# A change to a kernel

A Trainium2 kernel in raw Bass. Each change is traced through the code before it is run; then its result is given, and at the end why.

## The inputs

The reference program's inputs, by name, type and shape:

~~~text
x: float32 [4, 512, 256]
cond_1024: float32 [4, 256]
L0_cond_adaln_mamba_w: float32 [256, 768]
L0_cond_adaln_mamba_b: float32 [768]
L0_cond_adaln_mlp_w: float32 [256, 768]
L0_cond_adaln_mlp_b: float32 [768]
L0_cond_mlp_w1: float32 [256, 512]
L0_cond_mlp_w2: float32 [256, 512]
L0_cond_mlp_w3: float32 [512, 256]
L0_cond_fwd_in_w: float32 [256, 1024]
L0_cond_fwd_xproj_w: float32 [512, 640]
L0_cond_fwd_dt_bias: float32 [512]
L0_cond_fwd_A_log: float32 [512, 64]
L0_cond_fwd_D: float32 [512]
L0_cond_fwd_out_w: float32 [512, 256]
L0_cond_bwd_in_w: float32 [256, 1024]
L0_cond_bwd_xproj_w: float32 [512, 640]
L0_cond_bwd_dt_bias: float32 [512]
L0_cond_bwd_A_log: float32 [512, 64]
L0_cond_bwd_D: float32 [512]
L0_cond_bwd_out_w: float32 [512, 256]
L1_cond_mat_qkv_w: float32 [768, 256]
L1_cond_q_bias: float32 [256]
L1_cond_v_bias: float32 [256]
L1_cond_scale_mul: float32 [1, 16, 1, 1]
L1_cond_proj_w: float32 [256, 256]
L1_cond_proj_b: float32 [256]
L1_cond_ada_w: float32 [1536, 256]
L1_cond_ada_b: float32 [1536]
L1_cond_fc1_w: float32 [1024, 256]
L1_cond_fc1_b: float32 [1024]
L1_cond_fc2_w: float32 [256, 1024]
L1_cond_fc2_b: float32 [256]
~~~

## The kernel

This version passes the check below. Parts that the changes do not touch are left out, as marked.

~~~python
from contextlib import ExitStack
import concourse.bass as bass
from concourse import mybir
F32 = mybir.dt.float32
BF16 = mybir.dt.bfloat16
ALU = mybir.AluOpType
ACT = mybir.ActivationFunctionType
AX = mybir.AxisListType
P = 128
B = 4
L = 512
D = 256
DI = 512
NS = 64
HID = 512
FF = 1024
H = 16
HD = D // H
TT = L // P
KD = D // P
KI = DI // P
KH = HID // P
KF = FF // P
LANE = 32
HG = P // LANE
NG = H // HG
STEPS = TT * NG
UNITS = TT * H
LEAD = 22
S_BANKS = 3
T_BANKS = 3
PAIR = 2
PAIRS = KI // PAIR
ROWS = 4
TURNS = NS // ROWS
HALF = ROWS // 2
SLOTS = 2
CREDIT = SLOTS * PAIRS
WEIGH_CREDIT = HALF * PAIRS + 1
EPS_MAMBA = 1e-5
EPS_LN = 1e-6
EPS_NORM = 1e-12
MAX_SCALE_MUL = 4.605170185988092
SHIFT, SCALE = 0, 1
GATE_MAMBA, GATE_MLP, GAMMA1, GAMMA2 = range(4)
Q_BIAS, V_BIAS, PROJ_B, FC2_B = range(4)
INPUTS = {
# ... lines 48 to 55 left out
    "dt_b": [P, 2, KI],
    "a_log": [P, 2, KI, NS],
    "d_skip": [P, 2, KI],
    "out_w": [P, 2, KI, D],
    "w12": [P, 2, KD, HID],
    "w3": [P, KH, D],
    "qkv_w": [P, KD, 3 * D],
    "row_b": [4, D],
    "scale_mul": [1, H],
    "proj_w": [P, NG, D],
    "fc1_w": [P, KD, FF],
    "fc1_b": [P, KF],
    "fc2_w": [P, KF, D],
}
def build(nc, inp, out):
    ctx = ExitStack()
    with ctx:
        def sb(name, shape, dtype=F32):
            return ctx.enter_context(nc.sbuf_tensor(name, shape, dtype))
        def sem(name):
            return ctx.enter_context(nc.semaphore(name))
        ident = sb("ident", [P, P])
# ... lines 78 to 81 left out
        gate = sb("gate", [P, B, 4, D])
# ... lines 83 to 92 left out
        d_skip = sb("d_skip", [P, 2, KI])
        d_diag = sb("d_diag", [P, 2, KI, P])
        out_w = sb("out_w", [P, 2, KI, D])
        w3 = sb("w3", [P, KH, D])
        qkv_w = sb("qkv_w", [P, KD, 3 * D])
        row_b = sb("row_b", [P, 4, D])
        scale_mul = sb("scale_mul", [P, H])
        scale_cap = sb("scale_cap", [P, H])
        q_scale = sb("q_scale", [P, H])
        proj_w = sb("proj_w", [P, NG, D])
        fc1_b = sb("fc1_b", [P, KF])
        fc2_w = sb("fc2_w", [P, KF, D])
        x_in = sb("x_in", [P, TT, D])
        x_ssm = sb("x_ssm", [P, TT, D])
        x_mlp = sb("x_mlp", [P, TT, D])
        x_att = x_ssm
        x_out = x_mlp
        stats = sb("stats", [P, TT, 6])
        mean_var = sb("mean_var", [P, TT, 2])
# ... lines 112 to 115 left out
        h_t = sb("h_t", [P, KD, L])
# ... lines 117 to 127 left out
        c_spill = nc.dram_tensor("c_spill", [2 * B, TURNS, 2, HALF * L], F32).ap()
        state = states[:, 0:KI, :]
        log_part = state
        y_tok = y_gated[:, :, :, :].rearrange("p a k l -> p a (k l)").rearrange("p a (t c) -> p a t c", c=DI)
        y_chan = states[:, :, :].rearrange("p (a k) l -> p a k l", a=2)
        inflow_tok = [x[:].rearrange("p k l -> p (k l)").rearrange("p (t c) -> p t c", c=DI) for x in (xs, dtx)]
        mod_w = y_gated[:, :, :, :].rearrange("p a k l -> p (a k l)").rearrange("p (k i w d) -> p k i w d", k=KD, i=4, w=2)
        gate_w = log_part[:, :, :].rearrange("p k l -> p (k l)").rearrange("p (k g d) -> p k g d", k=KD, g=4)
        gate_b = c_rows[:, 0, :, :].rearrange("p a (g d) -> p (a g) d", d=D)
        b_tok = sb("b_tok", [P, TT, NS])
        gated = x_norm
        head_sum = sb("head_sum", [P, P])
        qk = xs[:, :, :]
        qk_sq = state[:, :, :]
        v_ones = silu_z[:].rearrange("p k (h e) -> p k h e", e=LANE)
        qk_pad = scan_in[:, :, :].rearrange("p r l -> p (r l)").rearrange("p (t g c) -> p t g c", t=TT, g=2 * NG)
        norm_sq = sb("norm_sq", [P, TT, 2 * H])
        norm = sb("norm", [P, TT, 2 * H])
        norm_max = sb("norm_max", [P, TT, 2 * H])
        norm_inv = sb("norm_inv", [P, TT, 2 * H])
        q_t = dt[:, :, :]
        k_t = dtx[:, :, :]
        probs_t = [y_gated[:, i // KI, i % KI, :] for i in range(2 * KI)] + [states[:, KI + i, :] for i in range(KI)]
        o_lanes = dtx_tok
        sum_inv = h_t
        biased = dt[:, 0:2, :].rearrange("p r l -> p (r l)").rearrange("p (t d) -> p t d", d=D)
        silu_a = log_part[:, :, :]
        ab = xs[:, :, :]
        gelu_h = y_gated[:, :, :, :].rearrange("p a k l -> p (a k) l")
        turned_pairs = [ctx.enter_context(nc.psum_tensor(f"turned{h}", [P, PAIR, L], F32)) for h in range(PAIRS)]
        banks = [turned_pairs[k // PAIR][:, k % PAIR, :] for k in range(KI)]
        banks += [ctx.enter_context(nc.psum_tensor(f"bank{i}", [P, 512], F32))[:] for i in range(KI, 8)]
        first_loaded = sem("first_loaded")
        ssm_loaded = sem("ssm_loaded")
# ... lines 162 to 220 left out
        res_mm = sem("res_mm")
        res_biased = sem("res_biased")
        res_gated = sem("res_gated")
# ... lines 224 to 238 left out
        qk_t_ready = sem("qk_t_ready")
        scores_mm = sem("scores_mm")
        neg_ready = sem("neg_ready")
        q_max_turned = sem("q_max_turned")
        q_max_ready = sem("q_max_ready")
        scores_t_mm = sem("scores_t_mm")
        probs_t_ready = sem("probs_t_ready")
        pv_mm = sem("pv_mm")
        lanes_ready = sem("lanes_ready")
        sums_spread = sem("sums_spread")
        sum_inv_ready = sem("sum_inv_ready")
        o_ready = sem("o_ready")
        pads_zero = sem("pads_zero")
        head_sum_ready = sem("head_sum_ready")
        fc1_mm = sem("fc1_mm")
        fc1_ready = sem("fc1_ready")
        FIRST = ["cond", "mod_w", "mod_b", "gate_w", "gate_b"]
        SSM = ["dt_b", "a_log", "d_skip", "out_w"]
        REST = ["w3", "qkv_w", "row_b", "scale_mul", "proj_w", "fc1_b", "fc2_w"]
        home = dict(cond=cond[:], mod_w=mod_w, mod_b=mod_b[:], gate_w=gate_w, gate_b=gate_b, in_w0=in_w0[:], in_w1=in_w0[:], xproj_w0=xproj_w0[:],
                    xproj_w1=xproj_w0[:],                    dt_b=dt_b[:], a_log=a_log[:], d_skip=d_skip[:], out_w=out_w[:], w12=w12, w3=w3[:], qkv_w=qkv_w[:],
                    row_b=row_b[:], scale_mul=scale_mul[:], proj_w=proj_w[:], fc1_w=fc1_w[:], fc1_b=fc1_b[:], fc2_w=fc2_w[:])
        ROW_INPUTS = ("gate_b", "row_b", "scale_mul")
        def load(eng, name, signal):
            if name[-1] in "01":
                src = inp[name[:-1]][int(name[-1])]
            else:
                src = inp[name].partition_broadcast(P) if name in ROW_INPUTS else inp[name]
            if name == "scale_mul":
                src = inp[name][0, :].partition_broadcast(P)
            eng.dma_start(home[name], src).then_inc(signal, 16)
        def slot_pair(ring, j, h):
            at = (j % SLOTS) * KI + h * PAIR
            return ring[:, at:at + PAIR, :]
        def flat(pair, time):
            return pair.rearrange("p k l -> p (k l)")[:, time]
        RES = 4
# ... lines 276 to 280 left out
        def _(sp):
            sp.sem_inc(out_stored, 16)
            for name in FIRST:
                load(sp, name, first_loaded)
            sp.dma_start(x_in[:], x_rows[0]).then_inc(x_loaded, 16)
            load(sp, "in_w0", in0_loaded)
            load(sp, "xproj_w0", xproj0_loaded)
            for name in SSM:
                load(sp, name, ssm_loaded)
            for name in REST:
                load(sp, name, rest_loaded)
            def spread_rows(n):
                with sp.Fori(0, TURNS) as m:
                    for half in range(2):
                        row = n * NS + m * ROWS + half * HALF
                        sp.wait_ge(weighed, (row - HALF) * PAIRS + WEIGH_CREDIT)
                        sp.dma_start(c_rows[:, half, :, :].rearrange("p j l -> p (j l)"),
                                     c_spill[n, bass.ds(m, 1), half, :].partition_broadcast(P)).then_inc(c_loaded[half], 16)
            def spill(n):
                sp.wait_ge(c_t_ready, n + 1)
                sp.dma_start(c_spill[bass.ds(n, 1)].rearrange("a m h (j l) -> (a m h j) l", l=L), c_t[:]).then_inc(c_spilled, 16)
                sp.wait_ge(c_spilled, (n + 1) * 16)
            def turns(b, last):
                spill(b * 2)
                sp.wait_ge(b_tok_mm, b * 2 + 1)
                load(sp, "in_w1", in0_loaded)
                load(sp, "xproj_w1", xproj0_loaded)
                spread_rows(b * 2)
                spill(b * 2 + 1)
                sp.wait_ge(b_tok_mm, b * 2 + 2)
                load(sp, "w12", w12_loaded)
                sp.dma_start(fc1_w[:], inp["fc1_w"]).then_inc(fc1_loaded, 16)
                spread_rows(b * 2 + 1)
                if not last:
                    sp.wait_ge(res_ready, (b * RES + 1) * 2)
                    sp.dma_start(x_in[:], x_rows[b + 1]).then_inc(x_loaded, 16)
                    sp.wait_ge(mlp_mm, (b + 1) * 2 * KH)
                    load(sp, "xproj_w0", xproj0_loaded)
                    sp.wait_ge(fc1_mm, (b + 1) * KF)
                    load(sp, "in_w0", in0_loaded)
                sp.wait_ge(res_ready, (b * RES + RES) * 2)
                sp.dma_start(out_rows[b], x_out[:]).then_inc(out_stored, 16)
            with sp.Fori(0, B - 1) as b:
                turns(b, False)
            turns(B - 1, True)
            sp.wait_ge(out_stored, 16 * (B + 1))
        @block.gpsimd
        def _(pool):
            pool.memset(ident[:], 0.0).then_inc(ident_zero, 1)
            pool.wait_ge(ident_zero, 1)
            pool.affine_select(out=ident[:], in_=ident[:], compare_op=ALU.not_equal, fill=1.0, base=0,
                               pattern=[[-1, P]], channel_multiplier=1).then_inc(ident_ready, 1)
            pool.wait_ge(ident_ready, 1)
            pool.wait_ge(ssm_loaded, 16 * len(SSM))
            for d in range(2):
                for k in range(KI):
                    pool.tensor_scalar(d_diag[:, d, k, :], ident[:], d_skip[:, d, k:k + 1], None,
                                       ALU.mult).then_inc(diag_ready, 1)
            for i in range(HG):
                lane = i * LANE + HD
                pool.tensor_copy(head_sum[:, i * LANE:(i + 1) * LANE],
                                 ident[:, lane:lane + 1].to_broadcast([P, LANE])).then_inc(head_sum_ready, 1)
            pool.sem_inc(weighed, WEIGH_CREDIT)
            with pool.Fori(0, B) as b:
                for d in range(2):
                    n = b * 2 + d
                    for k in range(KI):
                        pool.wait_ge(dt_ready, n * KI + k + 1)
                        pool.tensor_tensor(dtx[:, k, :], dt[:, k, :], xs[:, k, :], ALU.mult).then_inc(dtx_ready, 1)
                    pool.wait_ge(dtx_ready, (n + 1) * KI)
                    pool.sem_inc(wait_over, 1)
                    with pool.Fori(0, TURNS) as m:
                        for j in range(ROWS):
                            row = n * NS + m * ROWS + j
                            pool.wait_ge(c_loaded[j // HALF], (n * TURNS + m + 1) * 16)
                            c_row = c_rows[:, j // HALF, j % HALF, :].unsqueeze(1).to_broadcast([P, PAIR, L])
                            for h in range(PAIRS):
                                pair = slot_pair(states, j, h)
                                pool.wait_ge(scanned, row * PAIRS + h + 1 + CREDIT)
                                pool.tensor_tensor(pair, pair, c_row, ALU.mult).then_inc(weighed, 1)
                pool.wait_ge(y_ready, (b + 1) * 2 * TT)
                pool.sem_inc(wait_over, 1)
                pool.memset(qk_pad[:], 0.0).then_inc(pads_zero, 1)
                pool.wait_ge(pads_zero, b + 1)
                pool.sem_inc(wait_over, 1)
                key_lanes = qk_pad[:, :, NG:2 * NG, :].rearrange("p t g (h e) -> p t (g h) e", e=LANE)
                pool.memset(key_lanes[:, :, :, HD:HD + 1], -1.0).then_inc(pads_ready, 1)
                pool.memset(v_ones[:], 1.0).then_inc(ones_ready, 1)
                for t in range(TT):
                    pool.wait_ge(qk_ready, b * TT + t + 1)
                    pool.tensor_tensor(qk_sq[:, t, :], qk[:, t, :], qk[:, t, :], ALU.mult).then_inc(sq_ready, 1)
                for g in range(NG - 1):
                    pool.wait_ge(lanes_ready, b * NG + g + 1)
                    pool.wait_ge(sum_inv_ready, b * NG + g + 1)
                    pool.tensor_tensor(o_lanes[:, g, :], o_lanes[:, g, :], sum_inv[:, g % 2, :],
                                       ALU.mult).then_inc(o_ready, 1)
        @block.scalar
        def _(act):
            act.wait_ge(first_loaded, 16 * len(FIRST))
            act.activation(silu_cond[:], cond[:], ACT.Silu).then_inc(cond_ready, 1)
            act.wait_ge(ssm_loaded, 16 * len(SSM))
            act.activation(a_exp[:], a_log[:], ACT.Exp).then_inc(a_exp_done, 1)
            act.wait_ge(cap_ready, 1)
            act.activation(q_scale[:], scale_cap[:], ACT.Exp).then_inc(q_scale_ready, 1)
            def ln(b, i):
                n = b * 4 + i
                act.wait_ge(ln_var, n + 1)
                act.activation(std[:], var_eps[:], ACT.Sqrt).then_inc(ln_std, 1)
                act.wait_ge(ln_turned, n + 1)
                act.activation(h_t[:, 1, :], banks[1], ACT.Identity, bias=mod[:, i, SHIFT, 1, bass.ds(b, 1)],
                               scale=mod[:, i, SCALE, 1, bass.ds(b, 1)]).then_inc(ln_ready, 1)
# ... lines 392 to 396 left out
            with act.Fori(0, B) as b:
                ln(b, 0)
                for d in range(2):
# ... lines 400 to 405 left out
                    for k in range(KI):
                        at = n * KI + k + 1
                        act.wait_ge(dt_relu, at)
                        act.activation(log_part[:, k, :], banks[k], ACT.Abs,
                                       bias=dt_b[:, d, k:k + 1]).then_inc(dt_abs, 1)
                        act.wait_ge(dt_abs, at)
                        act.activation(log_part[:, k, :], log_part[:, k, :], ACT.Exp, scale=-1.0).then_inc(dt_exp, 1)
                        act.wait_ge(dt_exp, at)
                        act.activation(log_part[:, k, :], log_part[:, k, :], ACT.Ln, bias=1.0).then_inc(dt_log, 1)
                    act.wait_ge(b_tok_mm, n + 1)
                    act.activation(b_tok[:].rearrange("p t s -> p (t s)"), banks[KI + 1][:, 0:TT * NS],
                                   ACT.Copy).then_inc(b_tok_ready, 1)
                    for t in range(TT):
                        act.wait_ge(dtx_turned, n * TT + t + 1)
                        act.activation(dtx_tok[:, t, :], banks[t], ACT.Copy).then_inc(dtx_tok_ready, 1)
                    act.wait_ge(b_tok_ready, n + 1)
                    act.wait_ge(dtx_tok_ready, (n + 1) * TT)
# ... lines 423 to 437 left out
                for k in range(KI):
                    act.wait_ge(y_turned, b * 2 * KI + k + 1)
                    act.activation(y_chan[:, 0, k, :], banks[k], ACT.Copy).then_inc(y_chan_act, 1)
                for k in range(KI // 2):
                    act.wait_ge(y_turned, b * 2 * KI + KI + k + 1)
                    act.activation(y_chan[:, 1, k, :], banks[KI + k], ACT.Copy).then_inc(y_chan_act, 1)
                ln(b, 1)
                for m in range(KH):
# ... lines 446 to 450 left out
                for i in range(0, 2 * NG, 2):
                    act.wait_ge(qk_turned, b * 2 * NG + i + 1)
                    to = q_t[:, i, :] if i < NG else k_t[:, i - NG, :]
                    act.activation(to, banks[i], ACT.Copy).then_inc(qk_t_ready, 1)
                def q_max(g):
                    act.wait_ge(q_max_turned, b * NG + g + 1)
                    act.activation(q_t[:, g, :], banks[6], ACT.Copy).then_inc(q_max_ready, 1)
                def lanes(g):
                    act.wait_ge(pv_mm, (b * NG + g + 1) * TT)
                    act.activation(o_lanes[:, g, :], banks[7], ACT.Copy).then_inc(lanes_ready, 1)
                q_max(0)
                for v in range(UNITS):
                    g, at = v // STEPS, v % STEPS
                    act.wait_ge(scores_t_mm, b * UNITS + v + 1)
                    if v >= len(probs_t):
                        act.wait_ge(pv_mm, b * NG * TT + (v - len(probs_t)) // HG + 1)
                    act.activation(probs_t[v % len(probs_t)], banks[S_BANKS + v % T_BANKS], ACT.Exp,
                                   scale=-1.0).then_inc(probs_t_ready, 1)
                    if g and at == HG:
                        lanes(g - 1)
                    if g + 1 < NG and at == STEPS - 3:
                        q_max(g + 1)
                lanes(NG - 1)
                ln(b, 3)
                for m in range(KF):
                    act.wait_ge(fc1_mm, b * KF + m + 1)
                    act.activation(gelu_h[:, m, :], banks[m], ACT.Gelu, bias=fc1_b[:, m:m + 1]).then_inc(fc1_ready, 1)
        @block.tensor
        def _(pe):
            pe.wait_ge(ident_ready, 1)
            pe.wait_ge(first_loaded, 16 * len(FIRST))
            pe.wait_ge(cond_ready, 1)
            pe.sem_inc(inflow_turned, CREDIT)
# ... lines 484 to 498 left out
                        pe.wait_ge(gate_ready, u - 3)
                    for kc in range(KD):
                        last = pe.matmul(banks[1 + u % 4][:, 0:D], c[:, kc, b:b + 1].to_broadcast([P, P]),
                                         gate_w[:, kc, g, :], start=(kc == 0), stop=(kc == KD - 1))
                    last.then_inc(gate_mm, 1)
            pe.wait_ge(gate_ready, 4 * B)
            pe.wait_ge(mod_ready, 2)
            pe.wait_ge(ssm_loaded, 16 * len(SSM))
            pe.wait_ge(diag_ready, 2 * KI)
            pe.wait_ge(head_sum_ready, HG)
            def ln(b, i):
                n = b * 4 + i
                for t in range(TT):
                    pe.wait_ge(ln_norm, n * TT + t + 1)
                    for f in range(KD):
                        last = pe.transpose(banks[f][:, t * P:(t + 1) * P], x_norm[:, t, f * P:(f + 1) * P], ident[:])
                last.then_inc(ln_turned, 1)
                pe.wait_ge(ln_ready, (n + 1) * KD)
            def turn_inflow(n, m, j, h):
                row = n * NS + m * ROWS + j
                pe.wait_ge(inflow_tok_ready, row + 1)
                pe.wait_ge(scanned, (row - 1) * PAIRS + h + 1 + CREDIT)
                for k in range(h * PAIR, (h + 1) * PAIR):
                    for t in range(TT):
                        last = pe.transpose(banks[k][:, t * P:(t + 1) * P], inflow_tok[j % SLOTS][:, t, k * P:(k + 1) * P],
                                            ident[:])
                last.then_inc(inflow_turned, 1)
            def sum_up(n, m, j, h):
                row = n * NS + m * ROWS + j
                pe.wait_ge(weighed, row * PAIRS + h + 1 + WEIGH_CREDIT)
                for k in range(h * PAIR, (h + 1) * PAIR):
                    for t in range(TT):
                        last = pe.matmul(banks[KI + t][:, k * P:(k + 1) * P], states[:, (j % SLOTS) * KI + k, t * P:(t + 1) * P],
                                         ident[:], is_transpose=True, start=False, stop=True, skip_group_check=True)
                last.then_inc(summed, 1)
            def row_step(n, m, j, first=False, last=False):
                if not last:
                    turn_inflow(n, m + (j + 1) // ROWS, (j + 1) % ROWS, 0)
                if not first:
                    sum_up(n, m + (j - 1) // ROWS, (j - 1) % ROWS, 1)
                if not last:
                    turn_inflow(n, m + (j + 1) // ROWS, (j + 1) % ROWS, 1)
                sum_up(n, m, j, 0)
            def residual_rows(lhs, rhs, steps):
                for t in range(TT):
                    for c in range(steps):
                        last = pe.matmul(banks[t // 2][:, (t % 2) * D:(t % 2 + 1) * D], lhs(c, t), rhs(c),
                                         start=(c == 0), stop=(c == steps - 1))
                    if t % 2:
                        last.then_inc(res_mm, 1)
            with pe.Fori(0, B) as b:
                ln(b, 0)
# ... lines 551 to 612 left out
                for d in range(2):
                    for k in range(KI):
# ... lines 615 to 619 left out
                        for t in range(TT):
                            last = pe.matmul(banks[t][:, 0:D], y_chan[:, d, k, t * P:(t + 1) * P], out_w[:, d, k, :],
                                             start=(d == 0 and k == 0), stop=(d == 1 and k == KI - 1))
                            if d == 1 and k == KI - 1 and t % 2:
                                last.then_inc(res_mm, 1)
                ln(b, 1)
                pe.wait_ge(rest_loaded, 16 * len(REST))
# ... lines 627 to 651 left out
                def scores(u):
                    t, g, i = u % STEPS // HG, u // STEPS, u % HG
                    if u >= S_BANKS:
                        pe.wait_ge(neg_ready, b * UNITS + u - S_BANKS + 1)
                    a = slice(i * LANE, (i + 1) * LANE)
                    pe.matmul(banks[u % S_BANKS], q_t[a, g, t * P:(t + 1) * P], k_t[a, g, :], start=True,
                              stop=True).then_inc(scores_mm, 1)
                def turn_q_max(g):
                    pe.wait_ge(neg_ready, b * UNITS + (g + 1) * STEPS)
                    if g >= 2:
                        pe.wait_ge(sum_inv_ready, b * NG + g - 1)
                    for t in range(TT):
                        last = pe.transpose(banks[6][:, t * P:(t + 1) * P], qk_pad[:, t, g, :], ident[:])
                    last.then_inc(q_max_turned, 1)
                def scores_t(v):
                    g, kt, i = v // STEPS, v % STEPS // HG, v % HG
                    if v % STEPS == 0:
                        pe.wait_ge(q_max_ready, b * NG + g + 1)
                    if v >= T_BANKS:
                        pe.wait_ge(probs_t_ready, b * UNITS + v - T_BANKS + 1)
                    a = slice(i * LANE, (i + 1) * LANE)
                    pe.matmul(banks[S_BANKS + v % T_BANKS], k_t[a, g, kt * P:(kt + 1) * P], q_t[a, g, :], start=True,
                              stop=True).then_inc(scores_t_mm, 1)
                def weigh(g, kt):
                    v = g * STEPS + kt * HG
                    pe.wait_ge(probs_t_ready, b * UNITS + v + HG)
                    if g and kt == 0:
                        pe.wait_ge(lanes_ready, b * NG + g)
                    for i in range(HG):
                        last = pe.matmul(banks[7][i * LANE:(i + 1) * LANE, :], v_ones[:, kt, g * HG + i, :],
                                         probs_t[(v + i) % len(probs_t)], start=(kt == 0),
                                         stop=(kt == TT - 1), tile_position=(0, i * LANE))
                    last.then_inc(pv_mm, 1)
                def spread_sums(g):
                    pe.wait_ge(lanes_ready, b * NG + g + 1)
                    pe.matmul(banks[6], head_sum[:], o_lanes[:, g, :], start=True, stop=True).then_inc(sums_spread, 1)
                for u in range(LEAD):
                    scores(u)
                    if u == STEPS + S_BANKS - 1:
                        turn_q_max(0)
                for v in range(UNITS):
                    if v + LEAD < UNITS:
                        scores(v + LEAD)
                    scores_t(v)
                    g, at = v // STEPS, v % STEPS
                    if v >= 2 * HG - 1 and v % HG == HG - 1:
                        weigh((v - HG) // STEPS, (v - HG) % STEPS // HG)
                    if g and at == STEPS // 2:
                        spread_sums(g - 1)
                    if g + 1 < NG and at == STEPS - 3:
                        turn_q_max(g + 1)
                weigh(NG - 1, TT - 1)
                pe.wait_ge(neg_ready, (b + 1) * UNITS)
                for g in range(NG):
                    if g == NG - 1:
                        spread_sums(g)
                    pe.wait_ge(o_ready, b * NG + g + 1)
                    for t in range(TT):
                        last = pe.matmul(banks[t][:, 0:D], o_lanes[:, g, t * P:(t + 1) * P], proj_w[:, g, :],
                                         start=(g == 0), stop=(g == NG - 1))
                        if g == NG - 1 and t % 2:
                            last.then_inc(res_mm, 1)
                ln(b, 3)
                pe.wait_ge(fc1_loaded, 16 * (b + 1))
                for m in range(KF):
                    for kc in range(KD):
                        last = pe.matmul(banks[m], fc1_w[:, kc, m * P:(m + 1) * P], h_t[:, kc, :],
                                         start=(kc == 0), stop=(kc == KD - 1))
                    last.then_inc(fc1_mm, 1)
                pe.wait_ge(fc1_ready, (b + 1) * KF)
                residual_rows(lambda c, t: gelu_h[:, c, t * P:(t + 1) * P], lambda c: fc2_w[:, c, :], KF)
        @block.vector
        def _(dve):
            dve.wait_ge(first_loaded, 16 * len(FIRST))
            dve.wait_ge(mod_mm, 1)
            dve.tensor_tensor(mod[:].rearrange("p i w f b -> p (i w f) b"),
                              banks[0][:, 0:16 * B].rearrange("p (g b) -> p g b", b=B),
                              mod_b[:].rearrange("p i w f -> p (i w f)").unsqueeze(2).to_broadcast([P, 16, B]),
                              ALU.add).then_inc(mod_sum, 1)
            dve.wait_ge(mod_sum, 1)
            one_plus = mod[:, :, SCALE, :, :].rearrange("p i f b -> p i (f b)")
            dve.tensor_scalar(one_plus, one_plus, 1.0, None, ALU.add).then_inc(mod_ready, 2)
            for b in range(B):
                for g in range(4):
                    u = b * 4 + g
                    dve.wait_ge(gate_mm, u + 1)
                    dve.tensor_tensor(gate[:, b, g, :], banks[1 + u % 4][:, 0:D], gate_b[:, g, :],
                                      ALU.add).then_inc(gate_ready, 1)
            dve.wait_ge(a_exp_done, 1)
            dve.tensor_scalar(a_neg[:], a_exp[:], -1.0, None, ALU.mult).then_inc(a_ready, 1)
            dve.wait_ge(rest_loaded, 16 * len(REST))
            dve.tensor_scalar(scale_cap[:], scale_mul[:], MAX_SCALE_MUL, None, ALU.min).then_inc(cap_ready, 1)
# ... lines 744 to 747 left out
            def ln(b, i, x, eps):
                n = b * 4 + i
                for t in range(TT if i == 0 else 0):
                    dve.bn_stats(stats[:, t, :], x[:, t, :]).then_inc(ln_stat, 1)
                dve.wait_ge(ln_stat, (n + 1) * TT)
                dve.sem_inc(wait_over, 1)
                for t in range(TT):
                    dve.bn_aggr(mean_var[:, t, :], stats[:, t, :]).then_inc(ln_aggr, 1)
                dve.wait_ge(ln_aggr, (n + 1) * TT)
                dve.tensor_scalar(var_eps[:], mean_var[:, :, 1], eps, None, ALU.add).then_inc(ln_var, 1)
                dve.wait_ge(ln_std, n + 1)
                dve.reciprocal(rstd[:], std[:]).then_inc(ln_rstd, 1)
                dve.wait_ge(ln_rstd, n + 1)
                for t in range(TT):
                    dve.tensor_scalar(x_norm[:, t, :], x[:, t, :], mean_var[:, t, 0:1], rstd[:, t:t + 1],
                                      ALU.subtract, ALU.mult).then_inc(ln_norm, 1)
                dve.wait_ge(ln_turned, n + 1)
                dve.tensor_scalar(h_t[:, 0, :], banks[0], mod[:, i, SCALE, 0, bass.ds(b, 1)], mod[:, i, SHIFT, 0, bass.ds(b, 1)],
                                  ALU.mult, ALU.add).then_inc(ln_ready, 1)
            def add_up(b, i, n, tiles):
                dve.wait_ge(res_gated, n + 1)
                dve.tensor_tensor(x_of[i + 1][:, tiles, :], x_of[i][:, tiles, :], gated[:, tiles, :],
                                  ALU.add).then_inc(res_ready, 1)
                if i + 1 < RES:
                    dve.wait_ge(res_ready, n + 1)
                    for t in range(tiles.start, tiles.stop):
                        dve.bn_stats(stats[:, t, :], x_of[i + 1][:, t, :]).then_inc(ln_stat, 1)
            def residual(b, i, g, bias=None):
                for p in range(2):
                    n = (b * RES + i) * 2 + p
                    tiles = slice(2 * p, 2 * p + 2)
                    dve.wait_ge(res_mm, n + 1)
                    if i == 0:
                        for t in range(2 * p, 2 * p + 2):
                            last = dve.tensor_tensor(gated[:, t, :], banks[t][:, 0:D], gate[:, b, g, :], ALU.mult)
                        last.then_inc(res_gated, 1)
                        add_up(b, i, n, tiles)
                        continue
                    if i == 2:
                        for t in range(2 * p, 2 * p + 2):
                            last = dve.tensor_tensor(biased[:, t, :], banks[t][:, 0:D], row_b[:, bias, :], ALU.add)
                        last.then_inc(res_biased, 1)
                        dve.wait_ge(res_biased, b * 4 + p + 1)
                        dve.tensor_tensor(gated[:, tiles, :], biased[:, tiles, :],
                                          gate[:, b, g, :].unsqueeze(1).to_broadcast([P, 2, D]), ALU.mult).then_inc(res_gated, 1)
                        add_up(b, i, n, tiles)
                        continue
                    src = banks[p].rearrange("p (t d) -> p t d", d=D)
                    if bias is not None:
                        dve.tensor_tensor(biased[:, tiles, :], src, row_b[:, bias:bias + 1, :].to_broadcast([P, 2, D]),
                                          ALU.add).then_inc(res_biased, 1)
                        dve.wait_ge(res_biased, b * 4 + (2 if i == 3 else 0) + p + 1)
                        src = biased[:, tiles, :]
                    dve.tensor_tensor(gated[:, tiles, :], src, gate[:, b, g, :].unsqueeze(1).to_broadcast([P, 2, D]),
                                      ALU.mult).then_inc(res_gated, 1)
                    add_up(b, i, n, tiles)
            def add_log(n, k):
                dve.wait_ge(dt_relu, n * KI + k + 1)
                dve.wait_ge(dt_log, n * KI + k + 1)
                dve.tensor_tensor(dt[:, k, :], dt[:, k, :], log_part[:, k, :], ALU.add).then_inc(dt_ready, 1)
            with dve.Fori(0, B) as b:
                dve.wait_ge(x_loaded, (b + 1) * 16)
                ln(b, 0, x_in, EPS_MAMBA)
                for d in range(2):
# ... lines 812 to 817 left out
                    for k in range(KI):
                        dve.wait_ge(xproj_mm, at + k + 1)
                        dve.tensor_scalar(dt[:, k, :], banks[k], dt_b[:, d, k:k + 1], 0.0,
                                          ALU.add, ALU.max).then_inc(dt_relu, 1)
                        if k:
                            add_log(n, k - 1)
# ... lines 824 to 828 left out
                    with dve.Fori(0, TURNS) as m:
                        for j in range(ROWS):
                            row = n * NS + m * ROWS + j
                            for h in range(PAIRS):
# ... lines 833 to 835 left out
                                dve.tensor_tensor_scan(flat(slot_pair(states, j, h), time), flat(slot_pair(decay, j, h), time),
                                                       flat(turned_pairs[h][:], time), 0.0, ALU.mult, ALU.add).then_inc(scanned, 1)
                    dve.wait_ge(summed, (n + 1) * NS * PAIRS + CREDIT)
                    for t in range(TT):
                        dve.tensor_tensor(y_tok[:, d, t, :], banks[KI + t], silu_z[:, t, :], ALU.mult).then_inc(y_ready, 1)
                for k in range(KI // 2, KI):
                    dve.wait_ge(y_turned, b * 2 * KI + KI + k + 1)
# ... lines 843 to 846 left out
                for m in range(KH):
                    dve.wait_ge(mlp_silu, b * KH + m + 1)
                    dve.wait_ge(mlp_mm, (b * KH + m + 1) * 2)
                    dve.tensor_tensor(ab[:, m, :], banks[4 + m], silu_a[:, m, :], ALU.mult).then_inc(mlp_ready, 1)
                residual(b, 1, GATE_MLP)
                ln(b, 2, x_mlp, EPS_LN)
                dve.wait_ge(ones_ready, b + 1)
                def sum_squares(t):
                    dve.wait_ge(sq_ready, b * TT + t + 1)
                    dve.tensor_reduce(norm_sq[:, t, :], qk_sq[:, t, :].rearrange("p (h e) -> p h e", e=HD), AX.X,
                                      ALU.add).then_inc(norm_sq_ready, 1)
                for t in range(TT):
                    dve.wait_ge(qkv_mm, b * TT + t + 1)
                    dve.tensor_tensor(qk[:, t, 0:D], banks[t][:, 0:D], row_b[:, Q_BIAS, :], ALU.add)
                    dve.tensor_copy(qk[:, t, D:2 * D], banks[t][:, D:2 * D]).then_inc(qk_ready, 1)
                    dve.tensor_tensor(v_ones[:, t, :, 0:HD], banks[4 + t][:, 0:D].rearrange("p (h e) -> p h e", e=HD),
                                      row_b[:, V_BIAS, :].rearrange("p (h e) -> p h e", e=HD),
                                      ALU.add).then_inc(v_ready, 1)
                    if t:
                        sum_squares(t - 1)
# ... lines 867 to 869 left out
                dve.wait_ge(norm_max_ready, b + 1)
                dve.reciprocal(norm_inv[:], norm_max[:]).then_inc(norm_inv_ready, 1)
                dve.wait_ge(norm_inv_ready, b + 1)
                dve.tensor_tensor(norm_inv[:, :, 0:H], norm_inv[:, :, 0:H],
                                  q_scale[:].unsqueeze(1).to_broadcast([P, TT, H]), ALU.mult).then_inc(q_inv_ready, 1)
                dve.tensor_scalar(norm_inv[:, :, H:2 * H], norm_inv[:, :, H:2 * H], -1.0, None,
                                  ALU.mult).then_inc(q_inv_ready, 1)
                dve.wait_ge(q_inv_ready, (b + 1) * 2)
                dve.wait_ge(pads_ready, b + 1)
                for t in range(TT):
                    pad = qk_pad[:, t, :, :].rearrange("p g (h e) -> p (g h) e", e=LANE)
                    dve.tensor_tensor(pad[:, :, 0:HD], qk[:, t, :].rearrange("p (h e) -> p h e", e=HD),
                                      norm_inv[:, t, :].unsqueeze(2).to_broadcast([P, 2 * H, HD]),
                                      ALU.mult).then_inc(qk_unit, 1)
                for i in range(1, 2 * NG, 2):
                    dve.wait_ge(qk_turned, b * 2 * NG + i + 1)
                    to = q_t[:, i, :] if i < NG else k_t[:, i - NG, :]
                    dve.tensor_copy(to, banks[i]).then_inc(qk_t_ready, 1)
                def least(u):
                    t, g, i = u % STEPS // HG, u // STEPS, u % HG
                    dve.wait_ge(scores_mm, b * UNITS + u + 1)
                    lane = i * LANE + HD
                    dve.tensor_reduce(qk_pad[:, t, g, lane:lane + 1], banks[u % S_BANKS], AX.X,
                                      ALU.min).then_inc(neg_ready, 1)
                def invert(g):
                    dve.wait_ge(sums_spread, b * NG + g + 1)
                    if g >= 2:
                        dve.wait_ge(o_ready, b * NG + g - 1)
                    dve.reciprocal(sum_inv[:, g % 2, :], banks[6]).then_inc(sum_inv_ready, 1)
                for u in range(UNITS):
                    least(u)
                    if u >= LEAD and (u - LEAD) // STEPS and (u - LEAD) % STEPS == STEPS // 2:
                        invert((u - LEAD) // STEPS - 1)
                for g in range(2, NG):
                    invert(g)
                dve.wait_ge(lanes_ready, (b + 1) * NG)
                dve.wait_ge(sum_inv_ready, (b + 1) * NG)
                dve.tensor_tensor(o_lanes[:, NG - 1, :], o_lanes[:, NG - 1, :], sum_inv[:, (NG - 1) % 2, :],
                                  ALU.mult).then_inc(o_ready, 1)
                residual(b, 2, GAMMA1, PROJ_B)
                ln(b, 3, x_att, EPS_LN)
                residual(b, 3, GAMMA2, FC2_B)
def kernel(**inputs):
    import numpy as np
    import concourse.bacc as bacc
    from concourse.bass_utils import run_bass_kernel_spmd
    a = {k: np.asarray(v) for k, v in inputs.items()}
    def cut(w):
        return w.reshape(-1, P, *w.shape[1:]).swapaxes(0, 1)
    def in_lanes(w):
        padded = np.zeros((NG, HG, LANE, D), np.float32)
        padded[:, :, 0:HD, :] = w.reshape(NG, HG, HD, D)
        return padded.reshape(NG, P, D).swapaxes(0, 1)
    mamba_w, mlp_w, ada_w = a["L0_cond_adaln_mamba_w"], a["L0_cond_adaln_mlp_w"], a["L1_cond_ada_w"].T
    mamba_b, mlp_b, ada_b = a["L0_cond_adaln_mamba_b"], a["L0_cond_adaln_mlp_b"], a["L1_cond_ada_b"]
    def col(w, i):
        return w[..., i * D:(i + 1) * D]
    pairs_w = [(col(mamba_w, 0), col(mamba_w, 1)), (col(mlp_w, 0), col(mlp_w, 1)),
               (col(ada_w, 4), col(ada_w, 2)), (col(ada_w, 5), col(ada_w, 3))]
    pairs_b = [(col(mamba_b, 0), col(mamba_b, 1)), (col(mlp_b, 0), col(mlp_b, 1)),
               (col(ada_b, 4), col(ada_b, 2)), (col(ada_b, 5), col(ada_b, 3))]
    gates_w = [col(mamba_w, 2), col(mlp_w, 2), col(ada_w, 0), col(ada_w, 1)]
    gates_b = [col(mamba_b, 2), col(mlp_b, 2), col(ada_b, 0), col(ada_b, 1)]
    def both(name):
        return np.stack([cut(a[f"L0_cond_{d}_{name}"]) for d in ("fwd", "bwd")], 1)
    laid = {
# ... lines 936 to 943 left out
        "dt_b": both("dt_bias"),
        "a_log": both("A_log"),
        "d_skip": both("D"),
        "out_w": both("out_w"),
        "w12": np.stack([cut(a["L0_cond_mlp_w1"]), cut(a["L0_cond_mlp_w2"])], 1),
        "w3": cut(a["L0_cond_mlp_w3"]),
        "qkv_w": cut(a["L1_cond_mat_qkv_w"].T),
        "row_b": np.stack([a[f"L1_cond_{v}"] for v in ("q_bias", "v_bias", "proj_b", "fc2_b")], 0),
        "scale_mul": a["L1_cond_scale_mul"].reshape(1, H),
        "proj_w": in_lanes(a["L1_cond_proj_w"].T),
        "fc1_w": cut(a["L1_cond_fc1_w"].T),
        "fc1_b": cut(a["L1_cond_fc1_b"]),
        "fc2_w": cut(a["L1_cond_fc2_w"].T),
    }
    nc = bacc.Bacc("TRN2", target_bir_lowering=False, num_devices=1)
    arrays, aps = {}, {}
    for name, shape in INPUTS.items():
        arrays[f"in_{name}"] = np.ascontiguousarray(laid[name]).reshape(shape)
        aps[name] = nc.dram_tensor(f"in_{name}", shape, F32, kind="ExternalInput").ap()
    out = nc.dram_tensor("out", [B, L, D], F32, kind="ExternalOutput").ap()
# ... lines 964 to 967 left out
~~~

## The check

Each version is built for the chip and then run in the instruction-level simulator with its race detector on. The run must end, and the outputs must be finite and agree with the reference within bounds. A version can fail by a data race, a semaphore race, a deadlock, NaN or inf, wrong values, a read of memory that it has not written, or a refusal by the build. The simulator fills memory that was never written with NaN and refuses most reads of bytes that still belong to an earlier tile.

## Change 1, to the kernel above

~~~diff
--- before.py
+++ after.py
@@ -62,7 +62,7 @@
     "qkv_w": [P, KD, 3 * D],
     "row_b": [4, D],
     "scale_mul": [1, H],
-    "proj_w": [P, NG, D],
+    "proj_w": [P, KD, D],
     "fc1_w": [P, KD, FF],
     "fc1_b": [P, KF],
     "fc2_w": [P, KF, D],
@@ -99,7 +99,7 @@
         scale_mul = sb("scale_mul", [P, H])
         scale_cap = sb("scale_cap", [P, H])
         q_scale = sb("q_scale", [P, H])
-        proj_w = sb("proj_w", [P, NG, D])
+        proj_w = sb("proj_w", [P, KD, D])
         fc1_b = sb("fc1_b", [P, KF])
         fc2_w = sb("fc2_w", [P, KF, D])
         x_in = sb("x_in", [P, TT, D])
@@ -136,7 +136,6 @@
         gate_b = c_rows[:, 0, :, :].rearrange("p a (g d) -> p (a g) d", d=D)
         b_tok = sb("b_tok", [P, TT, NS])
         gated = x_norm
-        head_sum = sb("head_sum", [P, P])
         qk = xs[:, :, :]
         qk_sq = state[:, :, :]
         v_ones = silu_z[:].rearrange("p k (h e) -> p k h e", e=LANE)
@@ -149,7 +148,9 @@
         k_t = dtx[:, :, :]
         probs_t = [y_gated[:, i // KI, i % KI, :] for i in range(2 * KI)] + [states[:, KI + i, :] for i in range(KI)]
         o_lanes = dtx_tok
-        sum_inv = h_t
+        sum_inv = sb("sum_inv", [P, 2, TT, HG])
+        o_rows = state[:, 0:2, :].rearrange("p r l -> p (r l)").rearrange("p (t d) -> p t d", d=D)
+        o_t = state[:, 2:2 + KD, :]
         biased = dt[:, 0:2, :].rearrange("p r l -> p (r l)").rearrange("p (t d) -> p t d", d=D)
         silu_a = log_part[:, :, :]
         ab = xs[:, :, :]
@@ -245,11 +246,12 @@
         probs_t_ready = sem("probs_t_ready")
         pv_mm = sem("pv_mm")
         lanes_ready = sem("lanes_ready")
-        sums_spread = sem("sums_spread")
+        lanes_turned = sem("lanes_turned")
         sum_inv_ready = sem("sum_inv_ready")
         o_ready = sem("o_ready")
+        o_turned = sem("o_turned")
+        o_t_ready = sem("o_t_ready")
         pads_zero = sem("pads_zero")
-        head_sum_ready = sem("head_sum_ready")
         fc1_mm = sem("fc1_mm")
         fc1_ready = sem("fc1_ready")
         FIRST = ["cond", "mod_w", "mod_b", "gate_w", "gate_b"]
@@ -336,10 +338,6 @@
                 for k in range(KI):
                     pool.tensor_scalar(d_diag[:, d, k, :], ident[:], d_skip[:, d, k:k + 1], None,
                                        ALU.mult).then_inc(diag_ready, 1)
-            for i in range(HG):
-                lane = i * LANE + HD
-                pool.tensor_copy(head_sum[:, i * LANE:(i + 1) * LANE],
-                                 ident[:, lane:lane + 1].to_broadcast([P, LANE])).then_inc(head_sum_ready, 1)
             pool.sem_inc(weighed, WEIGH_CREDIT)
             with pool.Fori(0, B) as b:
                 for d in range(2):
@@ -369,11 +367,6 @@
                 for t in range(TT):
                     pool.wait_ge(qk_ready, b * TT + t + 1)
                     pool.tensor_tensor(qk_sq[:, t, :], qk[:, t, :], qk[:, t, :], ALU.mult).then_inc(sq_ready, 1)
-                for g in range(NG - 1):
-                    pool.wait_ge(lanes_ready, b * NG + g + 1)
-                    pool.wait_ge(sum_inv_ready, b * NG + g + 1)
-                    pool.tensor_tensor(o_lanes[:, g, :], o_lanes[:, g, :], sum_inv[:, g % 2, :],
-                                       ALU.mult).then_inc(o_ready, 1)
         @block.scalar
         def _(act):
             act.wait_ge(first_loaded, 16 * len(FIRST))
@@ -471,6 +464,8 @@
                     if g + 1 < NG and at == STEPS - 3:
                         q_max(g + 1)
                 lanes(NG - 1)
+                act.wait_ge(o_turned, b + 1)
+                act.activation(o_t[:, 1, :], banks[1], ACT.Copy).then_inc(o_t_ready, 1)
                 ln(b, 3)
                 for m in range(KF):
                     act.wait_ge(fc1_mm, b * KF + m + 1)
@@ -505,7 +500,6 @@
             pe.wait_ge(mod_ready, 2)
             pe.wait_ge(ssm_loaded, 16 * len(SSM))
             pe.wait_ge(diag_ready, 2 * KI)
-            pe.wait_ge(head_sum_ready, HG)
             def ln(b, i):
                 n = b * 4 + i
                 for t in range(TT):
@@ -659,7 +653,7 @@
                 def turn_q_max(g):
                     pe.wait_ge(neg_ready, b * UNITS + (g + 1) * STEPS)
                     if g >= 2:
-                        pe.wait_ge(sum_inv_ready, b * NG + g - 1)
+                        pe.wait_ge(o_ready, b * NG + g - 1)
                     for t in range(TT):
                         last = pe.transpose(banks[6][:, t * P:(t + 1) * P], qk_pad[:, t, g, :], ident[:])
                     last.then_inc(q_max_turned, 1)
@@ -682,9 +676,11 @@
                                          probs_t[(v + i) % len(probs_t)], start=(kt == 0),
                                          stop=(kt == TT - 1), tile_position=(0, i * LANE))
                     last.then_inc(pv_mm, 1)
-                def spread_sums(g):
+                def turn_lanes(g):
                     pe.wait_ge(lanes_ready, b * NG + g + 1)
-                    pe.matmul(banks[6], head_sum[:], o_lanes[:, g, :], start=True, stop=True).then_inc(sums_spread, 1)
+                    for t in range(TT):
+                        last = pe.transpose(banks[6][:, t * P:(t + 1) * P], o_lanes[:, g, t * P:(t + 1) * P], ident[:])
+                    last.then_inc(lanes_turned, 1)
                 for u in range(LEAD):
                     scores(u)
                     if u == STEPS + S_BANKS - 1:
@@ -697,20 +693,18 @@
                     if v >= 2 * HG - 1 and v % HG == HG - 1:
                         weigh((v - HG) // STEPS, (v - HG) % STEPS // HG)
                     if g and at == STEPS // 2:
-                        spread_sums(g - 1)
+                        turn_lanes(g - 1)
                     if g + 1 < NG and at == STEPS - 3:
                         turn_q_max(g + 1)
                 weigh(NG - 1, TT - 1)
-                pe.wait_ge(neg_ready, (b + 1) * UNITS)
-                for g in range(NG):
-                    if g == NG - 1:
-                        spread_sums(g)
-                    pe.wait_ge(o_ready, b * NG + g + 1)
-                    for t in range(TT):
-                        last = pe.matmul(banks[t][:, 0:D], o_lanes[:, g, t * P:(t + 1) * P], proj_w[:, g, :],
-                                         start=(g == 0), stop=(g == NG - 1))
-                        if g == NG - 1 and t % 2:
-                            last.then_inc(res_mm, 1)
+                turn_lanes(NG - 1)
+                pe.wait_ge(o_ready, (b + 1) * NG)
+                for t in range(TT):
+                    for f in range(KD):
+                        last = pe.transpose(banks[f][:, t * P:(t + 1) * P], o_rows[:, t, f * P:(f + 1) * P], ident[:])
+                last.then_inc(o_turned, 1)
+                pe.wait_ge(o_t_ready, (b + 1) * KD)
+                residual_rows(lambda c, t: o_t[:, c, t * P:(t + 1) * P], lambda c: proj_w[:, c, :], KD)
                 ln(b, 3)
                 pe.wait_ge(fc1_loaded, 16 * (b + 1))
                 for m in range(KF):
@@ -783,15 +777,6 @@
                         last.then_inc(res_gated, 1)
                         add_up(b, i, n, tiles)
                         continue
-                    if i == 2:
-                        for t in range(2 * p, 2 * p + 2):
-                            last = dve.tensor_tensor(biased[:, t, :], banks[t][:, 0:D], row_b[:, bias, :], ALU.add)
-                        last.then_inc(res_biased, 1)
-                        dve.wait_ge(res_biased, b * 4 + p + 1)
-                        dve.tensor_tensor(gated[:, tiles, :], biased[:, tiles, :],
-                                          gate[:, b, g, :].unsqueeze(1).to_broadcast([P, 2, D]), ALU.mult).then_inc(res_gated, 1)
-                        add_up(b, i, n, tiles)
-                        continue
                     src = banks[p].rearrange("p (t d) -> p t d", d=D)
                     if bias is not None:
                         dve.tensor_tensor(biased[:, tiles, :], src, row_b[:, bias:bias + 1, :].to_broadcast([P, 2, D]),
@@ -891,21 +876,22 @@
                     lane = i * LANE + HD
                     dve.tensor_reduce(qk_pad[:, t, g, lane:lane + 1], banks[u % S_BANKS], AX.X,
                                       ALU.min).then_inc(neg_ready, 1)
-                def invert(g):
-                    dve.wait_ge(sums_spread, b * NG + g + 1)
-                    if g >= 2:
-                        dve.wait_ge(o_ready, b * NG + g - 1)
-                    dve.reciprocal(sum_inv[:, g % 2, :], banks[6]).then_inc(sum_inv_ready, 1)
+                def divide(g):
+                    o = banks[6].rearrange("p (t i e) -> p t i e", t=TT, e=LANE)
+                    dve.wait_ge(lanes_turned, b * NG + g + 1)
+                    dve.reciprocal(sum_inv[:, g % 2, :, :], o[:, :, :, HD]).then_inc(sum_inv_ready, 1)
+                    dve.wait_ge(sum_inv_ready, b * NG + g + 1)
+                    dve.tensor_tensor(o_rows[:, :, g * HG * HD:(g + 1) * HG * HD].rearrange("p t (i e) -> p t i e", e=HD),
+                                      o[:, :, :, 0:HD], sum_inv[:, g % 2, :, :].unsqueeze(3).to_broadcast([P, TT, HG, HD]),
+                                      ALU.mult).then_inc(o_ready, 1)
                 for u in range(UNITS):
                     least(u)
                     if u >= LEAD and (u - LEAD) // STEPS and (u - LEAD) % STEPS == STEPS // 2:
-                        invert((u - LEAD) // STEPS - 1)
+                        divide((u - LEAD) // STEPS - 1)
                 for g in range(2, NG):
-                    invert(g)
-                dve.wait_ge(lanes_ready, (b + 1) * NG)
-                dve.wait_ge(sum_inv_ready, (b + 1) * NG)
-                dve.tensor_tensor(o_lanes[:, NG - 1, :], o_lanes[:, NG - 1, :], sum_inv[:, (NG - 1) % 2, :],
-                                  ALU.mult).then_inc(o_ready, 1)
+                    divide(g)
+                dve.wait_ge(o_turned, b + 1)
+                dve.tensor_copy(o_t[:, 0, :], banks[0]).then_inc(o_t_ready, 1)
                 residual(b, 2, GAMMA1, PROJ_B)
                 ln(b, 3, x_att, EPS_LN)
                 residual(b, 3, GAMMA2, FC2_B)
@@ -916,10 +902,6 @@
     a = {k: np.asarray(v) for k, v in inputs.items()}
     def cut(w):
         return w.reshape(-1, P, *w.shape[1:]).swapaxes(0, 1)
-    def in_lanes(w):
-        padded = np.zeros((NG, HG, LANE, D), np.float32)
-        padded[:, :, 0:HD, :] = w.reshape(NG, HG, HD, D)
-        return padded.reshape(NG, P, D).swapaxes(0, 1)
     mamba_w, mlp_w, ada_w = a["L0_cond_adaln_mamba_w"], a["L0_cond_adaln_mlp_w"], a["L1_cond_ada_w"].T
     mamba_b, mlp_b, ada_b = a["L0_cond_adaln_mamba_b"], a["L0_cond_adaln_mlp_b"], a["L1_cond_ada_b"]
     def col(w, i):
@@ -950,7 +932,7 @@
         "qkv_w": cut(a["L1_cond_mat_qkv_w"].T),
         "row_b": np.stack([a[f"L1_cond_{v}"] for v in ("q_bias", "v_bias", "proj_b", "fc2_b")], 0),
         "scale_mul": a["L1_cond_scale_mul"].reshape(1, H),
-        "proj_w": in_lanes(a["L1_cond_proj_w"].T),
+        "proj_w": cut(a["L1_cond_proj_w"].T),
         "fc1_w": cut(a["L1_cond_fc1_w"].T),
         "fc1_b": cut(a["L1_cond_fc1_b"]),
         "fc2_w": cut(a["L1_cond_fc2_w"].T),
~~~

### Trace

1. The diff, hunk by hunk.
- `INPUTS` and the SBUF tensor `proj_w`: [P, NG, D] becomes [P, KD, D], or 4 rows to 2.
- `head_sum` is removed. `sum_inv` becomes its own [P, 2, TT, HG] tensor. `o_rows` is a view of `state` rows 0-1, `o_t` of rows 2-3.
- Semaphores: `sums_spread` and `head_sum_ready` leave; `lanes_turned`, `o_turned` and `o_t_ready` arrive.
- Pool loses the `head_sum` copies and the multiplies of `o_lanes`.
- Act gains a copy of `banks[1]` into `o_t[:, 1, :]`.
- PE: the `head_sum_ready` wait goes; `turn_q_max` waits on `o_ready`; `spread_sums` becomes `turn_lanes` (transposes into bank 6); the tail transposes `o_rows` into banks 0-1 and projects through `residual_rows`.
- DVE: the `i == 2` branch of `residual` goes; `invert` becomes `divide`; a copy of `banks[0]` into `o_t[:, 0, :]` is added.
- Host: `in_lanes` is replaced by `cut` for `proj_w`.

2. Shapes and space. `proj_w` falls from 4096 to 2048 bytes per partition, `head_sum` frees 512, and `sum_inv` takes 2*4*4*4 = 128. SBUF use shrinks. One semaphore more in total. `o_rows` is 2*512 = 1024 elements, equal to TT*D = 4*256, so its rearrange fits. `cut` of a [256, 256] weight gives [128, 2, 256], which matches `[P, KD, D]`.

3. Are the operands of `divide` legal? `banks[6]` splits as t=4, i=4, e=32. The reciprocal reads `o[:, :, :, HD]`, [P, 4, 4], from PSUM and writes SBUF. The multiply has three free dims, one PSUM input and one SBUF input broadcast over e. The Trainium skill's PSUM page allows VectorE at most one tensor input from PSUM, which holds. Its output is the 64 columns of group g in `o_rows`.

4. Is the arithmetic right? `v_ones` is filled with 1.0 and only lanes 0..15 get values, so lane HD = 16 of each head carries the sum. After transposing, partition is the token and column is t*128 + i*32 + e. Group g holds heads 4g..4g+3, columns 64g..64g+63 of `o_rows`; four groups fill 256. The unpadded `proj_w` matches that channel order.

5. Do the views in `state` clash? Attention uses rows 0-3 of `states` only as `qk_sq`; `probs_t` takes rows KI and up. Pool's `qk_sq` writes precede `sq_ready`, and `sum_squares` reads on DVE ahead of `divide(0)`. The last `sum_squares` and the norm steps are partly left out, but normalization must precede the scores, which precede `divide`. Nothing found here.

6. The division on DVE: `divide` waits `sum_inv_ready` at b*NG+g+1 between reciprocal and multiply, so the read of `sum_inv` has a semaphore. All `o_ready` increments now come from DVE, in order g = 0, 1, 2, 3.

7. When are the divisions issued? UNITS = 64, STEPS = 16, LEAD = 22. The test `(u - LEAD) % STEPS == 8` with a nonzero quotient holds at u = 46 and u = 62, giving `divide(0)` and `divide(1)`. `divide(2)` and `divide(3)` follow after u = 63.

8. Bank 6 on PE for batch 0:
- `turn_q_max(0)` in the lead at u = 18, `turn_q_max(1)` at v = 13.
- `turn_lanes(0)` at v = 24, `turn_q_max(2)` at v = 29, `turn_lanes(1)` at v = 40.
- `turn_q_max(3)` at v = 45, `turn_lanes(2)` at v = 56, `turn_lanes(3)` after `weigh(3, 3)`.

9. Each overwrite of bank 6 from v = 24 to v = 56 against its former reader. `turn_lanes(0)` at 24 follows `scores_t(16)`, which waits `q_max_ready` 2. `turn_q_max(2)` waits `o_ready >= 1`, so `divide(0)` has finished both reads. `turn_lanes(1)` follows `scores_t(32)`, waiting `q_max_ready` 3. `turn_q_max(3)` waits `o_ready >= 2`, after `divide(1)`. `turn_lanes(2)` follows `scores_t(48)`, waiting `q_max_ready` 4. These are ordered.

10. Does anything order `turn_lanes(3)` behind `divide(2)`? Its only own wait is `pe.wait_ge(lanes_ready, b * NG + g + 1)`, here `lanes_ready >= 4`. That is raised by Act in `lanes(3)`, which waits `pv_mm >= 16` from PE. Act's other waits in the loop are `scores_t_mm`, `pv_mm` and `q_max_turned`, all PE increments.

11. Could an earlier PE wait carry the order indirectly? After v = 56, PE waits `probs_t_ready` and `lanes_ready`, both from Act. `scores(63)` was issued at v = 41 and its wait is `neg_ready >= 61`, raised before `divide(2)`. The last `o_ready` wait was 2. No DVE event later than `divide(1)` and the `least` reductions reaches PE before `turn_lanes(3)`.

12. What was there formerly? The old tail ran `spread_sums(3)` inside `for g in range(NG)`, after `pe.wait_ge(o_ready, b * NG + 3)` at g = 2. Pool raised that only after `sum_inv_ready` 3, hence after the bank 6 read of group 2. The rewritten tail puts `turn_lanes(NG - 1)` in front of `pe.wait_ge(o_ready, (b + 1) * NG)`, so that protection is gone. The removed `neg_ready` wait reached only through `least(63)`, so it did not cover the bank 6 read of group 2.

13. The conflicting accesses: `divide(2)` starts once `lanes_turned >= 3` and reads all of bank 6 twice (column 16 of each lane group, then columns 0..15). `turn_lanes(3)` writes the same 512 columns on all partitions. A slow DVE lets PE transpose over group 2's sums. `lanes_turned` at 4 still satisfies the wait for 3. The Trainium skill's PSUM page says VectorE and TensorE touching one bank and quadrant at once raise a collision, and that the hardware does not arbitrate. There are seven scores_t units and weighings between v = 56 and the end, so in time the division may well finish first, but no semaphore says so.

14. The remaining tail. The transposes of `o_rows` into banks 0-1 wait `o_ready >= 4`, which on DVE comes after every `least`. `residual_rows` waits `o_t_ready >= 2`, one from Act's copy of bank 1 and one from DVE's copy of bank 0, so both banks are free. It writes t = 0, 1 to bank 0 and t = 2, 3 to bank 1, matching `src = banks[p]`. `res_biased` at i == 2 waits b*4 + p + 1 with one increment per p, as in the removed branch.

15. Deadlock? `turn_q_max(3)` at v = 45 needs `divide(1)` at u = 62. That needs scores 0..62, issued by v = 40, and `turn_lanes(1)` at v = 40. For `turn_q_max(2)` at v = 29, `divide(0)` sits behind `least(46)`; `scores(46)` is issued at v = 24. No cycle.

16. Weighing. Shapes, arithmetic and progress hold. The finding is step 10: the bank 6 read of `divide(2)` and the write of `turn_lanes(3)` have no ordering path in every batch. Wrong values would be only a consequence on some schedules; the missing order exists on all of them, so the forecast is that the race detector reports bank 6 first.

Verdict before the run: it fails with a data race (chance of passing: 6 in 100).

### Result

The version failed with a data race.

~~~text
PsumBankConflict: PSUM bank conflict (core 0): PE WRITE(bank6) and the earlier DVE READ(bank6) both use PSUM bank 6, partitions 0-31, and nothing orders them: the earlier instruction is DVE instruction #463 and engine PE is only synchronized with DVE instructions through #461.
Prior Instruction I-5172 : DVE TensorTensor wait:S[sum_inv_ready]>=R[DVE_tmp_4784] out=[dt.float32@states_set+128:[[4096, 128], [256, 4], [1, 64]]] in=[dt.float32@bank6_set:[[512, 128], [32, 16], [1, 16]], dt.float32@sum_inv_set:[[32, 128], [1, 16], [0, 16]]] op=AluOpType.mult  update:S[o_ready]++1
Current Instruction I-4157 :  PE Matmult wait:S[lanes_ready]>=R[PE_tmp_3591] out=[dt.float32@bank6_set:[[512, 128], [1, 128]]] in=[dt.float32@ident_set:[[128, 128], [1, 128]], dt.float32@dtx_tok_set+1536:[[2048, 128], [1, 128]]] start_tensor_calc=True stop_tensor_calc=True is_transpose=True tile_size=(128, 128) tile_position=(0, 0) 
~~~

## Trying a fix

Steps 10 to 13 found this: DVE #463 is `divide(2)`'s multiply (`states_set+128`), the PE write is `turn_lanes(3)` (`dtx_tok_set+1536`), and #461 fits `least(63)`. The repair must hold that turn until `o_ready` counts group 2; earlier turns are already ordered.

~~~diff
--- before.py
+++ after.py
@@ -698,4 +698,5 @@
                         turn_q_max(g + 1)
                 weigh(NG - 1, TT - 1)
+                pe.wait_ge(o_ready, b * NG + NG - 1)
                 turn_lanes(NG - 1)
                 pe.wait_ge(o_ready, (b + 1) * NG)
~~~

The new wait for three `o_ready` increments in each batch is met only after the multiply of `divide(2)`, the last read of bank 6 before the overwrite. That division needs `turn_lanes(2)` at v = 56, already issued, so no cycle arises. All increments come from DVE in order, so no semaphore race is expected. The remaining risk is a hidden fault in the later tail or the left-out lines, which steps 5 and 14 make small. Chance of passing: 90 in 100.

The patched version passed the check.

The run confirms that waiting for the third `o_ready` before `turn_lanes(NG - 1)` closes the fault and that the check finds no second one; the patched version was not run on a chip. The patch cures the fault: that increment sits on the multiply of `divide(2)`. It gives up only the overlap of that division with the last turn, which one shared bank forbids anyway.

## Why change 1 failed

A write to a PSUM bank has to be ordered behind the last read of that bank by another engine where both touch the same 32-partition quadrant, whichever columns the two touch. The rule comes from the Trainium skill's PSUM page, which asks for semaphores by bank and quadrant. Before the change, `pe.wait_ge(o_ready, b * NG + g + 1)` at g = 2 gave that order ahead of `spread_sums(3)`.

A chip is exposed too (not run): the same page says a TensorE write against a VectorE access in one bank and quadrant at the same time raises `PSUM_COLLISION` and colliding reads return wrong data.

The trace in hindsight. Step 10 decided it, with steps 11 to 13 ruling out an indirect order, naming the lost wait and identifying the two accesses. Step 13 is too wide where it says that `divide(2)` reads all of bank 6 twice: the two reads together take 17 of each 32 columns, as its own parenthesis shows. The writes cover those columns, so its conclusion stands.

Steps 11 and 15 leave out `turn_q_max(3)`'s `neg_ready` wait for 64. It is met after `least(63)`, before `divide(2)`, so it closes nothing, and `scores(63)` is issued at v = 41, so it adds no cycle.

Step 5 partly rested on left-out lines about normalization. The patched version's pass bears its conclusion out in the simulator.

To carry over. When a change moves a PSUM bank's next write ahead of a wait, name, for a loop's last trips too, the semaphore by which the previous reader of that bank and quadrant on another engine reaches the writer; the guards of earlier trips may sit in a call that the last trip does not make.
